# Two graph-attention layers followed by a mixture-of-experts feed-forward block

A Trainium2 kernel in raw Bass, and a series of changes to it. Each change is traced through the code, then its result is given.

The kernel turns the edge list into a dense count matrix `CT`, uses it in a masked softmax for graph attention, and then runs a routed feed-forward block with a shared expert. Each engine has its own program in one block, and only hand-written semaphores order the engines. Values are split into a high and a low half-precision part, and `mm3` multiplies the parts on the tensor engine while the scalar, vector and GpSimd engines make them. `CT` is built in 5 passes of 5 chunks: the vector engine writes one-hots into the four slots of `OR` (`s_or`), the tensor engine accumulates into banks 0 to 4 of `PS` (`s_cm`), and the scalar engine copies each bank out and adds up its counts in `CS` (`s_ce`). If the summed count differs from `TOTAL`, a slower general path rebuilds `CT` through two slots of `OR`, ordered by `s_go` and `s_gu`.

## The inputs

The reference program's inputs, by name, type and shape:

~~~text
x: float32 [1250, 768]
src: int32 [21250]
dst: int32 [21250]
L0_gnn_W1: float32 [768, 2048]
L0_gnn_att_src1: float32 [4, 512]
L0_gnn_att_dst1: float32 [4, 512]
L0_gnn_b1: float32 [2048]
L0_gnn_W2: float32 [2048, 768]
L0_gnn_att_src2: float32 [1, 768]
L0_gnn_att_dst2: float32 [1, 768]
L0_gnn_b2: float32 [768]
L0_ffn_Wr: float32 [768, 8]
L0_ffn_w1: float32 [8, 768, 384]
L0_ffn_w3: float32 [8, 768, 384]
L0_ffn_w2: float32 [8, 384, 768]
L0_ffn_s1: float32 [768, 384]
L0_ffn_s3: float32 [768, 384]
L0_ffn_s2: float32 [384, 768]
~~~

## The kernel

This version passes the check below. Parts that the changes do not touch are left out, as marked.

~~~python
from contextlib import ExitStack
import numpy as np
import concourse.bass as bass
from concourse import mybir
ALU = mybir.AluOpType
ACT = mybir.ActivationFunctionType
AX = mybir.AxisListType
F32 = mybir.dt.float32
F16 = mybir.dt.float16
BF16 = mybir.dt.bfloat16
I32 = mybir.dt.int32
U32 = mybir.dt.uint32
SX = 64.0
SW = 1024.0
SA = 256.0
NEG = -1.0e30
EPS = 1e-5
SLOPE = 0.2
def build(nc, x, src, dst, W1, as1, ad1, b1, W2, as2, ad2, b2, Wr, w1, w3, w2, s1, s3, s2, out):
    N, D = x.shape
    NE = src.shape[0]
    H, C = as1.shape
    E, _, INNER = w1.shape
    T = 125
    NT = N // T
    KD = D // 128
    CH = C // 128
    NCH = H * CH
    KI = INNER // 128
    CAP = -(-N * 2 * 5 // (E * 4))
    SLOTS = CAP + CAP % 2
    SC = SLOTS // 4
    DH = D // 2
    BLK = [(0, 417), (417, 417), (834, 416)]
    assert NT * T == N and NE % T == 0 and SLOTS % 4 == 0
    ET = NE // T
    DC = 50
    NC = N // DC
    GC = 5
    GT = ET // (NC // GC)
    PADT = 4
    MARGIN = 250
    KC = NT * DC
    window = []
    for c in range(GC):
        lo = (c * DC * NE // N - MARGIN) // T
        hi = -(-((c + 1) * DC * NE // N + MARGIN) // T)
        window.append((lo + PADT, hi + PADT))
    assert window[0][0] >= 0 and window[-1][1] <= GT + 2 * PADT
    KT = ET + 2 * PADT
    selfs = [sorted({(c * DC) // T, (c * DC + DC - 1) // T}) for c in range(GC)]
    jobs = [[("e", t) for t in range(*window[c])] + [("s", t) for t in selfs[c]] for c in range(GC)]
    NJ = sum(len(j) for j in jobs)
    KA = KT + NT
    TOTAL = NE + N
    BASE = 16512
    names = [0]
    def at(off, shape, dt):
        names[0] += 1
        return nc.alloc_sbuf_tensor_at(f"sb{names[0]}", list(shape), dt, offset=BASE + off)
    o_ct, o_p, o_h, o_e = 0, 25024, 75040, 116000
    CT = at(o_ct, [T, NT, N], F16)
    P = at(o_p, [T, NT, 2, N], F16)
    OL = at(o_p, [T, KA, T], F16)
    XA = at(o_p, [T, NT, D], F32)
    HB = [at(o_h + b * 20480, [T, NT, 2, C], F16) for b in range(2)]
    ED = at(o_h + 20480, [85, 2, 2, T], I32)
    EF = at(o_h + 20480 + 2048, [85, 2, 2 * T], F32)
    EQ = at(o_h + 20480 + 4096, [85, 2, 2 * T], I32)
    EG = at(o_h + 20480 + 6144, [85, 2, 2 * T], F32)
    EK = at(o_h + 20480 + 8192, [85, 2, 2 * T], F32)
    OR = at(o_h + 20480 + 10240, [T, 4, KC], F16)
    H2 = at(o_h, [T, NT, 2, D + 2], F16)
    HT = [at(o_h + 32000, [128, 2, NCH, T], F16), None]
    o = o_e
    ROW = at(o, [T, 2, N], F32); o += 10016
    TMP = at(o, [T, 3, N], F32)
    W2G = [at(o + 3072 * b, [128, D], F32) for b in range(3)]; o += 15008
    MSK = at(o, [T, 2, N], BF16); o += 5024
    o_w2s = o
    XTR = at(o, [128, 3, 2, KD, T], F16); o += 9024
    W1S = at(o, [128, KD, 2, C], F16); o += 12288
    WST = at(o, [128, 2, D], F32); o += 6144
    YB = at(o, [128, 3, 417], F32)
    VJ = at(o, [128, D], F32); o += 5024
    RB = at(o, [128, 2, 417], F32); o += 3360
    H1O = at(o, [128, 2, 2, N], F16); o += 10016
    RDEN = at(o, [128, N], F32); o += 5024
    AR1 = at(o, [T, 2, 2, C], F32); o += 8192
    JNK = at(o, [T, C], F16); o += 1024
# ... lines 91 to 97 left out
    XN2 = at(0, [T, NT, D], F32)
    X2T = at(30720, [128, 2, KD, N], F16)
    WG = at(60736, [128, 3 * 2304], F32)
    WS = [at(88384 + b * 27648, [128, 2, 3 * 2304], F16) for b in range(2)]
    o_f = 177760
    AB = at(o_f, [128, 2, KI, N], F16); o = o_f + 15008
    AE = [at(o_f + b * 4704, [128, 2, KI, SLOTS], F16) for b in range(2)]
    SG = at(o, [128, 2, 512], F32); o += 4096
    YO = at(o, [SC, 2, D], F32); o += 6144
    assert o <= 203328 and o_w2s + 30720 <= o_f
    IND = at(0, [T, 2, NT, SLOTS], F16)
    XG = at(15680, [SC, 2, D], F32)
    S3T = at(21824, [24, N], BF16)
    O3T = [at(24352 + k * 2528, [24, N], BF16) for k in range(2)]
    XGT = [at(30720 + b * 9408, [128, 2, KD, SLOTS], F16) for b in range(2)]
    JN2 = at(30720 + 20000, [T, N], BF16)
    GR = at(0, [T, 4, D], F32)
    o = 207008
    def small(shape, dt):
        nonlocal o
        size = int(np.prod(shape[1:])) * {F32: 4, I32: 4, U32: 4, F16: 2, BF16: 2}[dt]
        t = at(o, shape, dt)
        o += -(-size // 32) * 32
        assert BASE + o <= 229344, o
        return t
# ... lines 123 to 126 left out
    TRI = small([T, T], F16)
# ... lines 128 to 130 left out
    LG = small([T, NT, E], F32)
# ... lines 132 to 134 left out
    KEY = at(o_k + 1280, [T, KA], F32)
    SLO = at(o_k + 2048, [T, KA], F32)
# ... lines 137 to 140 left out
    AL = small([T, 2, H + 1, NT], F32)
    ALF = small([T, H + 1, NT], F32)
    A2C = small([T, 2 * NT], F32)
    MX = small([T, NT], F32)
    ZZ = small([T, NT], F32)
    MM = small([T, NT], F32)
    AA = small([T, 2, NT], F32)
    TR = small([2 * NT, T], F32)
    CS = small([T, NC], F32)
    flag = small([128, 1], I32)
    QI = small([T, NT], I32)
    SD = small([T, NT], F32)
    def mid(shape, dt):
        nonlocal o
        size = int(np.prod(shape[1:])) * {F32: 4, I32: 4, U32: 4, F16: 2, BF16: 2}[dt]
        t = at(o, shape, dt)
        o += -(-size // 32) * 32
        return t
# ... lines 159 to 162 left out
    OK = [mid([T, NT, E], F32) for _ in range(2)]
    SS = mid([T, NT, E], F32)
    IK = mid([T, 2, NT], F32)
    WK = mid([T, 2, NT], F32)
    CA = mid([T, 3, 2, NT], F32)
    assert o <= o_w2s, (o, o_w2s)
    o = 203328
    OT = [mid([T, NT, E], F16) for _ in range(2)]
    RK = mid([T, 2, NT], F32)
    S3 = mid([T, NT, 24], BF16)
    O3 = [mid([T, NT, 24], BF16) for _ in range(2)]
    IDX = mid([T, 2, NT], U32)
    TOK = mid([SC, 4, E], U32)
    WRS = mid([128, KD, 2, E], F16)
    WRG = mid([128, KD, E], F32)
    MV = mid([T, NT, 2], F32)
    assert o <= 207008, o
    BS = at(o_f, [T, NT, 2, 6], F32)
    BS1 = at(o_h + 20480 + 14336, [T, NT, 2, 6], F32)
    MV1 = at(o_h + 20480 + 15360, [T, NT, 2], F32)
    def dram(name, shape, dt):
        return nc.dram_tensor(name, list(shape), dt, kind="Internal").ap()
    XTD = dram("xt_d", [NT, 128, 2 * KD * T], F16)
    MSKD = dram("mask_d", [NT, T, N], BF16)
    ALD = dram("al_d", [H + 1, NT, T], F32)
    AAD = dram("aa_d", [H + 1, 2 * NT, T], F32)
    H1D = dram("h1_d", [NT, 128, 2, NCH, T], F16)
    XND = dram("xn_d", [N, D], F32)
    YD = dram("y_d", [E * SLOTS, D], F32)
    ctx = ExitStack()
    with ctx:
        PS = ctx.enter_context(nc.psum_tensor("PS", [128, 8, 512], F32))
        PSF = PS[:, :, :].rearrange("p b n -> p (b n)")
        def ps16(dt):
            return PSF.bitcast(dt)
        PH, PB = ps16(F16), ps16(BF16)
        def col16(b, i):
            return 1024 * (b + i // 5) + (T + 1) * (i % 5)
        def blocks16(v, rows, b):
            return v[0:rows, 1024 * b:1024 * b + 2048].rearrange("p (a r) -> p a r", a=2)[
                :, :, 0:5 * (T + 1)].rearrange("p a (i n) -> p a i n", n=T + 1)[:, :, :, 0:T]
        def sem(name):
            return ctx.enter_context(nc.semaphore(name))
# ... lines 206 to 222 left out
        s_wh = sem("weight_hi_made")
        s_wl = sem("weight_slot_used")
        s_arep = sem("attention_vectors_loaded")
        s_proj = sem("projection_done")
        s_hh = sem("h_hi_made")
        s_hl = sem("h_used")
        s_ol = sem("source_onehots_made")
        s_or = sem("pair_onehot_made")
        s_cm = sem("pair_onehot_used")
        s_k2 = sem("keys_advanced")
        s_ce = sem("chunk_kept")
        s_cs = sem("count_sum_made")
        s_ct1 = sem("count_total_made")
        s_flag = sem("count_flag_made")
        s_go = sem("general_onehot_made")
        s_gu = sem("general_onehot_used")
        s_gd = sem("general_chunk_done")
        s_gk = sem("general_chunk_kept")
# ... lines 241 to 315 left out
        s_rr = sem("rank_rows_done")
        s_rk = sem("rank_rows_used")
        s_ind = sem("slots_onehot_made")
        s_tk = sem("token_table_done")
# ... lines 320 to 329 left out
        s_g1 = sem("expert_rows_added")
        s_fin = sem("out_stored")
        block = ctx.enter_context(nc.Block())
        def w1_use(h, k):
            return k if h == 0 else KD + NCH + (h - 1) * KD + k
        def v2_use(ch):
            return KD + ch
        HALF = 2304
        def ffn_weights(n):
            if n == 0:
                return s1, s3, s2
            return w1[n - 1], w3[n - 1], w2[n - 1]
        @block.sync
        def _(sp):
            sp.dma_start(ED[:, 0], src.rearrange("(a q p) -> q a p", a=2, p=T)).then_inc(s_edges, 16)
            sp.dma_start(ED[:, 1], dst.rearrange("(a q p) -> q a p", a=2, p=T)).then_inc(s_edges, 16)
            sp.dma_start(XA[:, :, :], x.rearrange("(i p) d -> p i d", p=T)).then_inc(s_x, 16)
            with nc.allow_non_contiguous_dma(reason="one small column load"):
                sp.dma_start(b1c[:, :], b1.rearrange("(c p) -> p c", p=128)).then_inc(s_b1, 16)
            def load_w(u, view):
                if u >= 2:
                    sp.wait_ge(s_wl, u - 1)
                sp.dma_start(WST[:, u % 2, 0:view.shape[1]], view).then_inc(s_wst[u % 2], 16)
            def load_w1(h):
                load_al(h)
                load_w1_rows(h, range(KD))
            def load_al(h):
                if h >= 2:
                    sp.wait_ge(s_hl, NT * (h - 1))
                sp.dma_start(AR1[:, h % 2, 0, :], as1[h:h + 1, :].to_broadcast([T, C])).then_inc(s_arep, 16)
                sp.dma_start(AR1[:, h % 2, 1, :], ad1[h:h + 1, :].to_broadcast([T, C])).then_inc(s_arep, 16)
            def load_w1_rows(h, ks):
                for k in ks:
                    load_w(w1_use(h, k), W1[128 * k:128 * k + 128, C * h:C * h + C])
            def store_xt(i):
                sp.wait_ge(s_xtl, i + 1)
                sp.dma_start(XTD[i], XTR[:, i % 3].rearrange("p a k n -> p (a k n)")).then_inc(s_xts[i % 3], 16)
            def slot_uses(v):
                return 16 * (v // 3 + 1)
            def load_xt(h, i):
                v = NT + NT * h + i
                if v - 3 < NT:
                    sp.wait_ge(s_xts[v % 3], slot_uses(v - 3))
                else:
                    sp.wait_ge(s_proj, v - 3 - NT + 1)
                if h == 0:
                    sp.wait_ge(s_xts[i % 3], slot_uses(i))
                sp.dma_start(XTR[:, v % 3].rearrange("p a k n -> p (a k n)"), XTD[i]).then_inc(s_xts[v % 3], 16)
            load_al(0)
            load_w1_rows(0, range(2))
            for i in range(NT):
                store_xt(i)
            load_w1_rows(0, range(2, KD))
            for i in range(NT):
                load_xt(0, i)
            for j in range(NT):
                sp.wait_ge(s_mm, j + 1)
                sp.dma_start(MSKD[j], MSK[:, j % 2, :]).then_inc(s_ms[j % 2], 16)
            sp.wait_ge(s_xn, NT)
            sp.dma_start(A2R[:, 0, :], as2.to_broadcast([128, D])).then_inc(s_a2v, 16)
            sp.dma_start(A2R[:, 1, :], ad2.to_broadcast([128, D])).then_inc(s_a2v, 16)
            for ch in range(NCH):
                load_w(v2_use(ch), W2[128 * ch:128 * ch + 128, :])
            def chain_row(h):
                sp.wait_ge(s_alc, h + 1)
                sp.dma_start(ALD[h], TR[0:NT, :]).then_inc(s_ald, 16)
                sp.wait_ge(s_ald, 16 * (h + 1))
                if h:
                    sp.wait_ge(s_p1, NT * h)
                    sp.wait_ge(s_p2, NT * h)
                sp.dma_start(ROW[:, 0, :], ALD[h:h + 1].rearrange("o a n -> o (a n)").to_broadcast([T, N])
                             ).then_inc(s_row, 16)
            def chain_mask(h, js):
                for j in js:
                    n = NT * h + j
                    if n < 2:
                        sp.wait_ge(s_ms[0], 16 * (NT // 2))
                        sp.wait_ge(s_ms[1], 16 * (NT // 2))
                    else:
                        sp.wait_ge(s_mu, n - 1)
                    sp.dma_start(MSK[:, j % 2, :], MSKD[j]).then_inc(s_ml[j % 2], 16)
            def chain_shift(h):
                sp.wait_ge(s_aac, h + 1)
                sp.dma_start(AAD[h], TR[:, :]).then_inc(s_aad, 16)
                sp.wait_ge(s_aad, 16 * (h + 1))
                sp.dma_start(ROW[:, :, :].rearrange("p a n -> p (a n)"),
                             AAD[h:h + 1].rearrange("o a n -> o (a n)").to_broadcast([T, 2 * N])
                             ).then_inc(s_rows, 16)
            def store_h1(h, c):
                g = CH * h + c
                sp.wait_ge(s_y6, 3 * (g + 1))
                for part in range(2):
                    sp.dma_start(H1D[:, :, part, g, :].rearrange("j p n -> p j n"),
                                 H1O[:, g % 2, part, :].rearrange("p (j n) -> p j n", n=T)
                                 ).then_inc(s_h1s[g % 2], 16)
            chain_row(0)
            chain_mask(0, range(NT))
            chain_shift(0)
            load_w1(1)
            for i in range(NT):
                load_xt(1, i)
            for h in range(H):
# ... lines 432 to 437 left out
                if h + 2 < H:
                    load_w1(h + 2)
                store_h1(h, 1)
                if h + 1 < H:
# ... lines 442 to 476 left out
            def load_ffn(n):
                a, b, c = ffn_weights(n)
                if n:
                    sp.wait_ge(s_wgh, 3 * n)
                    sp.wait_ge(s_wgl, 3 * n)
                sp.dma_start(WG[:, 0:HALF].rearrange("p (k i) -> p k i", k=KD),
                             a.rearrange("(k p) i -> p k i", p=128)).then_inc(s_wg, 16)
                sp.dma_start(WG[:, HALF:2 * HALF].rearrange("p (k i) -> p k i", k=KD),
                             b.rearrange("(k p) i -> p k i", p=128)).then_inc(s_wg, 16)
                sp.dma_start(WG[:, 2 * HALF:].rearrange("p (k i) -> p k i", k=KI),
# ... lines 487 to 505 left out
        def _(pool):
            made = [0]
            def link(ins):
                made[0] += 1
                ins.then_inc(s_const, 1)
                pool.wait_ge(s_const, made[0])
# ... lines 512 to 522 left out
            link(nc.gpsimd.memset(SLO[:, 0:KT], -1.0))
            link(nc.gpsimd.iota(SLO[:, KT:KA], [[0, NT]], base=0, channel_multiplier=1,
                                allow_small_or_imprecise_dtypes=True))
            link(nc.gpsimd.iota(MX[:, :], [[T, NT]], base=0, channel_multiplier=1,
# ... lines 527 to 529 left out
            def p_lo(h, i):
                q = NT * h + i
                pool.wait_ge(s_p5, q + 1)
                nc.gpsimd.tensor_tensor(P[:, i, 1, :], TMP[:, q % 3, :], P[:, i, 0, :], ALU.subtract
                                        ).then_inc(s_p6, 1)
# ... lines 535 to 568 left out
            def act_lo(n, dst, src_, hi):
                pool.wait_ge(s_ah, n + 1)
                nc.gpsimd.tensor_tensor(dst, src_, hi, ALU.subtract).then_inc(s_alo, 1)
# ... lines 572 to 575 left out
            def gather(g):
                e, c = divmod(g, 4)
                if g >= 2:
                    pool.wait_ge(s_xgt, g - 1)
                nc.gpsimd.indirect_dma_start(
                    out=XG[:, g % 2, :], out_offset=None, in_=XND[:, :],
                    in_offset=bass.IndirectOffsetOnAxis(ap=TOK[:, c, e:e + 1], axis=0),
                ).then_inc(s_xg[g % 2], 16)
# ... lines 584 to 611 left out
        def _(act):
            A = nc.scalar.activation
            act.wait_ge(s_var, 1)
            A(SD[:, :], MV1[:, :, 1], ACT.Sqrt).then_inc(s_sd, 1)
            for i in range(NT):
                act.wait_ge(s_xT, i + 1)
                if i >= 3:
                    act.wait_ge(s_xts[i % 3], 16 * (i // 3))
                b = 6 - 2 * (i % 2)
                A(XTR[:, i % 3, 0].rearrange("p (a k) n -> p a (k n)", a=2), PS[:, b:b + 2, 0:375],
                  ACT.Copy).then_inc(s_xth, 1)
            def w1_hi(h):
                if h:
                    act.wait_ge(s_proj, NT * h)
                for k in range(KD):
                    u = w1_use(h, k)
                    act.wait_ge(s_wst[u % 2], 16 * (u // 2 + 1))
                    A(W1S[:, k, 0, :], WST[:, u % 2, 0:C], ACT.Copy, scale=SW).then_inc(s_wh, 1)
            def h_hi(h, i):
                act.wait_ge(s_proj, NT * h + i + 1)
                if h >= 2 and i == 0:
                    act.wait_ge(s_att, 5 * (h - 1))
                A(HB[h % 2][:, i, 0, :], PS[0:T, 6 + i % 2, :], ACT.Copy, scale=1.0 / SW).then_inc(s_hh, 1)
            w1_hi(0)
            for i in range(NT):
                h_hi(0, i)
            act.sem_inc(s_ce, 1)
            with act.Fori(0, NC // GC) as g:
                for c in range(GC):
                    act.wait_ge(s_cm, 1 + g * NJ + sum(len(j) for j in jobs[:c + 1]))
                    A(CT[:, :, bass.ds((GC * g + c) * DC, DC)],
                      PS[0:T, c, 0:KC].rearrange("p (i n) -> p i n", n=DC), ACT.Copy,
                      accum_out=CS[:, bass.ds(GC * g + c, 1)]).then_inc(s_ce, 1)
            def p_branch(h, i):
                q = NT * h + i
                if i == 0:
                    act.wait_ge(s_rows, 16 * (h + 1))
                    act.wait_ge(s_al, h + 1)
                if q >= 3:
                    act.wait_ge(s_p6, q - 2)
                A(TMP[:, q % 3, :], ROW[:, 1, :], ACT.Identity, bias=ALF[:, h, i:i + 1]).then_inc(s_p1, 1)
            def p_exp(h, i):
                q = NT * h + i
                act.wait_ge(s_p2, q + 1)
                A(TMP[:, q % 3, :], TMP[:, q % 3, :], ACT.Exp).then_inc(s_p3, 1)
            def p_hi(h, i):
                q = NT * h + i
                act.wait_ge(s_p4, q + 1)
                if i == 0 and 0 < h <= H:
                    act.wait_ge(s_att, 5 * h)
                if q == 0:
                    act.wait_ge(s_ctok, 1)
                A(P[:, i, 0, :], TMP[:, q % 3, :], ACT.Copy).then_inc(s_p5, 1)
            def p_step(h, i):
                if i < NT:
                    p_branch(h, i)
                if 1 <= i <= NT:
                    p_exp(h, i - 1)
                if 2 <= i:
                    p_hi(h, i - 2)
# ... lines 672 to 718 left out
            def h2_hi(j):
                act.wait_ge(s_pj2, j + 1)
                b = 2 * (j % 2)
                A(H2[:, j, 0, 0:D].rearrange("p (a n) -> p a n", a=2), PS[0:T, b:b + 2, 0:DH], ACT.Copy,
                  scale=1.0 / SW).then_inc(s_h2h, 1)
# ... lines 724 to 750 left out
            def silu(n, w):
                act.wait_ge(s_gu2, n + 1)
                if n >= 2:
                    act.wait_ge(s_alo, n - 1)
                A(SG[:, n % 2, 0:w], PS[:, 2 * (n % 2), 0:w], ACT.Silu, scale=1.0 / (SX * SW)).then_inc(s_sg, 1)
            def act_hi(n, dst_, w):
                act.wait_ge(s_gx, n + 1)
                A(dst_, SG[:, n % 2, 0:w], ACT.Copy).then_inc(s_ah, 1)
# ... lines 759 to 765 left out
            def xg_hi(g):
                e, c = divmod(g, 4)
                act.wait_ge(s_xgt, g + 1)
                if c == 0 and e >= 2:
                    act.wait_ge(s_gu2, 9 + KI * (e - 1))
                b = 4 + 2 * (g % 2)
                A(XGT[e % 2][:, 0, :, SC * c:SC * c + SC].rearrange("p (a k) n -> p a k n", a=2),
                  PS[:, b:b + 2, 0:3 * SC].rearrange("p a (k n) -> p a k n", n=SC), ACT.Copy).then_inc(s_xgh, 1)
# ... lines 774 to 798 left out
        def _(dve):
            V = nc.vector
            made = [0]
            def link(ins):
                made[0] += 1
                ins.then_inc(s_dve, 1)
                dve.wait_ge(s_dve, made[0])
# ... lines 806 to 816 left out
            link(V.tensor_copy(MM[:, :], QI[:, :]))
            link(V.scalar_tensor_tensor(KEY[:, KT:KA], MM[:, :], 1000.0 - DC, ZZ[:, :], ALU.mult, ALU.add))
            dve.wait_ge(s_keyT, 1)
            link(V.tensor_copy(KEY[:, PADT:PADT + ET], PS[0:T, 7, 0:ET]))
# ... lines 821 to 833 left out
                V.tensor_scalar(MVt[:, :, 1], MVt[:, :, 1], EPS, None, ALU.add).then_inc(s_v, 1)
                dve.wait_ge(s_d, 1)
                link(V.reciprocal(SD[:, :], SD[:, :]))
                link(V.tensor_scalar(SD[:, :], SD[:, :], SX, None, ALU.mult))
            norm(XA, BS1, MV1, s_x, 16, s_var, s_sd)
            for i in range(NT):
                V.tensor_scalar(XA[:, i, :], XA[:, i, :], MV1[:, i, 0:1], SD[:, i:i + 1], ALU.subtract, ALU.mult
                                ).then_inc(s_xn, 1)
            for i in range(NT):
                dve.wait_ge(s_xth, i + 1)
                b = 6 - 2 * (i % 2)
                V.tensor_tensor(XTR[:, i % 3, 1].rearrange("p (a k) n -> p a (k n)", a=2), PS[:, b:b + 2, 0:375],
                                XTR[:, i % 3, 0].rearrange("p (a k) n -> p a (k n)", a=2), ALU.subtract
                                ).then_inc(s_xtl, 1)
            def w1_lo(h):
                for k in range(KD):
                    u = w1_use(h, k)
                    dve.wait_ge(s_wh, KD * h + k + 1)
                    V.scalar_tensor_tensor(W1S[:, k, 1, :], WST[:, u % 2, 0:C], SW, W1S[:, k, 0, :], ALU.mult,
                                           ALU.subtract).then_inc(s_wl, 1)
            def h_lo(h, i):
                q = NT * h + i
                if i == 0:
                    dve.wait_ge(s_arep, 32 * (h + 1))
                dve.wait_ge(s_hh, q + 1)
                for a in range(2):
                    V.tensor_tensor_reduce(JNK[:, :], PS[0:T, 6 + i % 2, :], AR1[:, h % 2, a, :],
                                           1.0 / (SX * SW), 0.0, ALU.mult, ALU.add, AL[:, a, h, i:i + 1]
                                           ).then_inc(s_dve, 1)
                    made[0] += 1
                    dve.wait_ge(s_dve, made[0])
                V.scalar_tensor_tensor(HB[h % 2][:, i, 1, :], PS[0:T, 6 + i % 2, :], 1.0 / SW,
                                       HB[h % 2][:, i, 0, :], ALU.mult, ALU.subtract).then_inc(s_hl, 1)
            w1_lo(0)
            for i in range(NT):
                h_lo(0, i)
            dve.wait_ge(s_xT, NT)
            with dve.Fori(0, KA // 4) as t:
                for u in range(4):
                    V.tensor_scalar(OL[:, bass.ds(4 * t + u, 1), :], iot[:, :].rearrange("p (o n) -> p o n", o=1),
                                    SLO[:, bass.ds(4 * t + u, 1)], None, ALU.is_equal).then_inc(s_ol, 1)
            with dve.Fori(0, NC // GC) as g:
                n = 0
                for c in range(GC):
                    for kind, t in jobs[c]:
                        col = (t + GT * g) if kind == "e" else (KT + t + 2 * g)
                        if n >= 4:
                            dve.wait_ge(s_cm, g * NJ + n - 2)
                        else:
                            dve.wait_ge(s_cm, g * NJ + 1)
                        V.tensor_scalar(OR[:, n % 4, :], iok[:, :], 1000.0 * c, KEY[:, bass.ds(col, 1)],
                                        ALU.add, ALU.is_equal).then_inc(s_or, 1)
                        n += 1
                dve.wait_ge(s_or, (g + 1) * NJ)
                V.tensor_scalar(KEY[:, :], KEY[:, :], -1000.0 * GC, None, ALU.add).then_inc(s_k2, 1)
                dve.wait_ge(s_k2, g + 1)
            dve.wait_ge(s_ce, 1 + NC)
            V.tensor_reduce(MX[:, 0:1], CS[:, :], AX.X, ALU.add).then_inc(s_cs, 1)
            dve.wait_ge(s_ct1, 1)
            V.tensor_copy(flag[:, :], PS[:, 7, 0:1]).then_inc(s_flag, 1)
            dve.wait_ge(s_flag, 1)
            total = dve.value_load(flag[0:1, 0:1])
            with dve.If(total != TOTAL):
                V.tensor_scalar(KEY[:, :], KEY[:, :], 1000.0 * NC, None, ALU.add).then_inc(s_gk, 1)
                dve.wait_ge(s_gk, 1)
                with dve.Fori(0, NC) as c:
                    with dve.Fori(0, KA // 2) as t:
                        for u in range(2):
                            dve.wait_ge(s_gu, 1 + c * KA + 2 * t + u)
                            V.tensor_scalar(OR[:, u, :], iok[:, :], 0.0, KEY[:, bass.ds(2 * t + u, 1)],
                                            ALU.add, ALU.is_equal).then_inc(s_go, 1)
                    dve.wait_ge(s_gd, c + 1)
                    V.tensor_copy(CT[:, :, bass.ds(c * DC, DC)],
                                  PS[0:T, 5, 0:KC].rearrange("p (i n) -> p i n", n=DC)).then_inc(s_gk, 1)
                    V.tensor_scalar(KEY[:, :], KEY[:, :], -1000.0, None, ALU.add).then_inc(s_gk, 1)
                    dve.wait_ge(s_gk, 2 * c + 3)
            V.tensor_copy(MX[:, 0:1], CS[:, 0:1]).then_inc(s_ctok, 1)
            for j in range(NT):
                dve.wait_ge(s_mt, j + 1)
                if j >= 2:
                    dve.wait_ge(s_ms[j % 2], 16 * (j // 2))
                b = 2 * (j % 3)
                V.tensor_scalar(MSK[:, j % 2, :].rearrange("p (a i n) -> p a i n", a=2, n=T),
                                blocks16(PH, T, b), 0.0, NEG, ALU.is_equal, ALU.mult).then_inc(s_mm, 1)
            dve.wait_ge(s_a2v, 32)
            for ch in range(NCH):
                u = v2_use(ch)
                dve.wait_ge(s_wst[u % 2], 16 * (u // 2 + 1))
                dve.wait_ge(s_wl, u)
                for a in range(2):
                    ins = V.tensor_tensor_reduce(VJ[:, :], WST[:, u % 2, :], A2R[:, a, :], SW, 0.0, ALU.mult,
                                                 ALU.add, V2F[:, ch, a:a + 1])
                    if a == 0:
                        link(ins)
                ins.then_inc(s_wl, 1)
            dve.wait_ge(s_wl, KD + NCH)
            link(V.tensor_copy(V2S[:, :, 0, :], V2F[:, :, :]))
            link(V.tensor_tensor(V2S[:, :, 1, :], V2F[:, :, :], V2S[:, :, 0, :], ALU.subtract))
            link(V.memset(A2C[:, :], 0.0))
            def chain_row(h):
                dve.wait_ge(s_alt, h + 1)
                if h:
                    dve.wait_ge(s_aad, 16 * h)
                V.tensor_copy(TR[0:NT, :], PS[0:NT, 6, 0:T]).then_inc(s_alc, 1)
            def chain_max(h, js):
                if js[0] == 0:
                    dve.wait_ge(s_row, 16 * (h + 1))
                for j in js:
                    n = NT * h + j
                    dve.wait_ge(s_ml[j % 2], 16 * (n // 2 + 1))
                    V.tensor_tensor_reduce(MSK[:, j % 2, :], MSK[:, j % 2, :], ROW[:, 0, :], 1.0, 3.0 * NEG,
                                           ALU.add, ALU.max, MX[:, j:j + 1]).then_inc(s_mu, 1)
            def chain_shift(h):
# ... lines 947 to 953 left out
            def chain_shift_rows(h):
                dve.wait_ge(s_aat, h + 1)
                dve.wait_ge(s_ald, 16 * (h + 1))
                V.tensor_copy(TR[:, :], PS[0:2 * NT, 6, 0:T]).then_inc(s_aac, 1)
            def p_leaky(h, i):
                q = NT * h + i
                dve.wait_ge(s_p1, q + 1)
                V.scalar_tensor_tensor(TMP[:, q % 3, :], ROW[:, 0, :], AL[:, 0, h, i:i + 1], TMP[:, q % 3, :],
                                       ALU.add, ALU.max).then_inc(s_p2, 1)
            def p_count(h, i):
                q = NT * h + i
                dve.wait_ge(s_p3, q + 1)
                V.scalar_tensor_tensor(TMP[:, q % 3, :], TMP[:, q % 3, :], 1.0, CT[:, i, :], ALU.min, ALU.mult
                                       ).then_inc(s_p4, 1)
            def p_step(h, i):
                if i < NT:
                    p_leaky(h, i)
                if 1 <= i <= NT:
                    p_count(h, i - 1)
# ... lines 973 to 995 left out
            def y_elu(h, c, b):
                y = 3 * (CH * h + c) + b
                n = BLK[b][1]
                dve.wait_ge(s_y2, y + 1)
                V.scalar_tensor_tensor(YB[:, y % 3, 0:n], YB[:, y % 3, 0:n], 1.0, RB[:, y % 2, 0:n], ALU.min,
                                       ALU.add).then_inc(s_y3, 1)
            def a2_add(g):
                dve.wait_ge(s_a2, g + 1)
                if g:
                    dve.wait_ge(s_a2r, g)
                V.tensor_tensor(A2C[:, :], A2C[:, :], PS[0:T, 7, 0:2 * NT], ALU.add).then_inc(s_a2r, 1)
# ... lines 1007 to 1048 left out
            def h2_lo(j):
                dve.wait_ge(s_h2h, j + 1)
                b = 2 * (j % 2)
                V.scalar_tensor_tensor(H2[:, j, 1, 0:D].rearrange("p (a n) -> p a n", a=2),
                                       PS[0:T, b:b + 2, 0:DH], 1.0 / SW,
                                       H2[:, j, 0, 0:D].rearrange("p (a n) -> p a n", a=2), ALU.mult,
                                       ALU.subtract).then_inc(s_h2l, 1)
# ... lines 1056 to 1076 left out
            def ffn_lo(n):
                for q in range(3):
                    dve.wait_ge(s_wgh, 3 * n + q + 1)
                    V.scalar_tensor_tensor(WS[n % 2][:, 1, HALF * q:HALF * q + HALF],
                                           WG[:, HALF * q:HALF * q + HALF], SW,
                                           WS[n % 2][:, 0, HALF * q:HALF * q + HALF], ALU.mult, ALU.subtract
                                           ).then_inc(s_wgl, 1)
# ... lines 1084 to 1098 left out
            def gate_up(n, w):
                dve.wait_ge(s_sg, n + 1)
                V.scalar_tensor_tensor(SG[:, n % 2, 0:w], PS[:, 2 * (n % 2) + 1, 0:w], SA / (SX * SW),
                                       SG[:, n % 2, 0:w], ALU.mult, ALU.mult).then_inc(s_gx, 1)
# ... lines 1103 to 1127 left out
                                 ALU.mult))
            link(V.tensor_tensor(SS[:, :, :], SS[:, :, :], LG[:, :, :], ALU.add))
            link(V.tensor_tensor(LG[:, :, :], OK[0][:, :, :], OK[1][:, :, :], ALU.add))
            link(V.tensor_scalar(LG[:, :, :], LG[:, :, :], -1.0, None, ALU.add))
            link(V.tensor_tensor(SS[:, :, :], SS[:, :, :], LG[:, :, :], ALU.add))
            for r in range(2):
                link(V.tensor_copy(S3[:, :, E * r:E * r + E], SS[:, :, :]))
                link(V.tensor_tensor(SS[:, :, :], SS[:, :, :], S3[:, :, E * r:E * r + E], ALU.subtract))
            link(V.memset(CA[:, :, :, :], 0.0))
            V.tensor_copy(S3[:, :, 2 * E:3 * E], SS[:, :, :]).then_inc(s_s3, 1)
            for n in range(9):
                gate_up(n, BLK[n % 3][1])
            for n in range(3):
                dve.wait_ge(s_s3t, n + 1)
                dve.wait_ge(s_xns, 16 * NT)
                dve.wait_ge(s_x2t, NT)
                V.tensor_copy([S3T, O3T[0], O3T[1]][n][:, :].rearrange("p (a j n) -> p a j n", a=2, n=T),
                              blocks16(PB, 24, 2 * n)).then_inc(s_s3c, 1)
            def rank(r):
                j, k = divmod(r, 2)
                t = 3 * (r % 2)
                R = PSF[0:T, 512 * t:512 * t + N]
                own = WK[:, k, j:j + 1]
                dve.wait_ge(s_rr, r + 1)
                if r:
                    dve.wait_ge(s_rk, r)
                if j:
                    V.tensor_scalar(JN2[:, 0:T * j], R[:, 0:T * j], own, None, ALU.is_ge, ALU.add,
                                    accum_out=CA[:, 0, k, j:j + 1]).then_inc(s_dve, 1)
                    made[0] += 1
                    dve.wait_ge(s_dve, made[0])
                link(V.tensor_scalar(JN2[:, T * j:N], R[:, T * j:N], own, None, ALU.is_gt, ALU.add,
                                     accum_out=CA[:, 1, k, j:j + 1]))
                V.scalar_tensor_tensor(JN2[:, 0:T], R[:, T * j:T * j + T], own, TRI[:, :], ALU.is_equal, ALU.mult,
                                       accum_out=CA[:, 2, k, j:j + 1]).then_inc(s_rk, 1)
            def shared_add(j):
                dve.wait_ge(s_sd3, j + 1)
                V.scalar_tensor_tensor(X2[:, j, :].rearrange("p (a n) -> p a n", a=2), PS[0:T, 6:8, 0:DH],
                                       1.0 / (SA * SW), X2[:, j, :].rearrange("p (a n) -> p a n", a=2),
                                       ALU.mult, ALU.add).then_inc(s_sdr, 1)
            dve.wait_ge(s_gu2, 9)
            for j in range(NT):
                rank(2 * j)
                rank(2 * j + 1)
                shared_add(j)
            dve.wait_ge(s_rk, 2 * NT)
            link(V.tensor_tensor(RK[:, :, :], CA[:, 0, :, :], CA[:, 1, :, :], ALU.add))
            link(V.tensor_tensor(RK[:, :, :], RK[:, :, :], CA[:, 2, :, :], ALU.add))
            for k in range(2):
                for j in range(NT):
# ... lines 1178 to 1213 left out
        def _(pe):
            M = nc.tensor.matmul
            def mm3(out_, lhs, rhs, first, last):
                for a, b in ((0, 0), (0, 1), (1, 0)):
                    ins = M(out_, lhs(a), rhs(b), start=first and a + b == 0, stop=last and a == 1)
                return ins
# ... lines 1220 to 1226 left out
            for i in range(NT):
# ... lines 1228 to 1232 left out
                b = 6 - 2 * (i % 2)
                for k in range(KD):
                    ins = nc.tensor.transpose(PS[:, b + k // 3, T * (k % 3):T * (k % 3) + T],
                                              XA[:, i, 128 * k:128 * k + 128], idf[0:T, 0:T])
                ins.then_inc(s_xT, 1)
            def proj(h):
                pe.wait_ge(s_wl, w1_use(h, KD - 1) + 1)
                for i in range(NT):
                    v = NT + NT * h + i
                    pe.wait_ge(s_xts[v % 3], 16 * (v // 3 + 1))
                    if i == 0 and h == 0:
                        pe.wait_ge(s_xtl, NT)
                    if NT * h + i >= 2:
                        pe.wait_ge(s_hl, NT * h + i - 1)
                    if i < 2 and h:
                        pe.wait_ge(s_alc, h)
                        if h >= 2:
                            pe.wait_ge(s_a2r, CH * (h - 1))
                    for k in range(KD):
                        ins = mm3(PS[0:T, 6 + i % 2, :], lambda a: XTR[:, v % 3, a, k, :],
                                  lambda b: W1S[:, k, b, :], k == 0, k == KD - 1)
                    ins.then_inc(s_proj, 1)
            def chain_row(h):
                if h < H:
                    pe.wait_ge(s_hl, NT * (h + 1))
                else:
                    pe.wait_ge(s_al4, 1)
                nc.tensor.transpose(PS[0:NT, 6, 0:T], AL[:, 0, h, :], idf[0:T, 0:T]).then_inc(s_alt, 1)
            def chain_shift(h):
                pe.wait_ge(s_aa, h + 1)
                nc.tensor.transpose(PS[0:2 * NT, 6, 0:T], AA[:, :, :].rearrange("p a i -> p (a i)"),
                                    idf[0:T, 0:T]).then_inc(s_aat, 1)
            proj(0)
            pe.wait_ge(s_ol, KA)
            pe.sem_inc(s_cm, 1)
            pe.sem_inc(s_gu, 1)
            with pe.Fori(0, NC // GC) as g:
                n = 0
                for c in range(GC):
                    pe.wait_ge(s_ce, 1 + GC * g)
                    for q, (kind, t) in enumerate(jobs[c]):
                        col = (t + GT * g) if kind == "e" else (KT + t + 2 * g)
                        pe.wait_ge(s_or, g * NJ + n + 1)
                        ins = M(PS[0:T, c, 0:KC], OL[:, bass.ds(col, 1), :], OR[:, n % 4, :], start=q == 0,
                                stop=q == len(jobs[c]) - 1)
                        ins.then_inc(s_cm, 1)
                        n += 1
            pe.wait_ge(s_cs, 1)
            M(PS[:, 7, 0:1], onesf[:, :], MX[:, 0:1], start=True, stop=True).then_inc(s_ct1, 1)
            pe.wait_ge(s_flag, 1)
            total = pe.value_load(flag[0:1, 0:1])
            with pe.If(total != TOTAL):
                with pe.Fori(0, NC) as c:
                    pe.wait_ge(s_gk, 2 * c + 1)
                    M(PS[0:T, 5, 0:KC], OL[:, 0, :], iok[:, :], start=True, stop=False)
                    with pe.Fori(0, KA // 2) as t:
                        for u in range(2):
                            pe.wait_ge(s_go, c * KA + 2 * t + u + 1)
                            M(PS[0:T, 5, 0:KC], OL[:, bass.ds(2 * t + u, 1), :], OR[:, u, :], start=False,
                              stop=False).then_inc(s_gu, 1)
                    M(PS[0:T, 5, 0:KC], OL[:, 0, :], iok[:, :], start=False, stop=True).then_inc(s_gd, 1)
            pe.wait_ge(s_ctok, 1)
            for j in range(NT):
                if j >= 3:
# ... lines 1297 to 1386 left out
            for i in range(NT):
# ... lines 1388 to 1390 left out
                b = 2 * (i % 2)
                for k in range(KD):
                    ins = nc.tensor.transpose(PS[:, b + k // 3, T * (k % 3):T * (k % 3) + T],
                                              XN2[:, i, 128 * k:128 * k + 128], idf[0:T, 0:T])
# ... lines 1395 to 1397 left out
            for j in range(NT):
                for k in range(KD):
                    ins = mm3(PS[0:T, 7, E * j:E * j + E], lambda a: X2T[:, a, k, T * j:T * j + T],
                              lambda r: WRS[:, k, r, :], k == 0, k == KD - 1)
            ins.then_inc(s_lg, 1)
            def gate_up(n, wb, rhs, w, m):
                if n >= 2:
                    pe.wait_ge(s_gx, n - 1)
                for q in range(2):
                    for k in range(KD):
                        ins = mm3(PS[:, 2 * (n % 2) + q, 0:w],
                                  lambda a: wb[:, a, HALF * q + INNER * k + 128 * m:HALF * q + INNER * k + 128 * m + 128],
                                  lambda r: rhs(r, k), k == 0, k == KD - 1)
                ins.then_inc(s_gu2, 1)
            pe.wait_ge(s_wgl, 3)
# ... lines 1413 to 1421 left out
            def rank_rows(r):
                j, k = divmod(r, 2)
                t = 3 * (r % 2)
                if r >= 2:
                    pe.wait_ge(s_rk, r - 1)
                for lo in range(0, N, 512):
                    w = min(512, N - lo)
# ... lines 1429 to 1431 left out
            def down(lhs, wb, o_):
                for q in range(2):
                    for m in range(KI):
                        ins = mm3(o_(q), lambda a: lhs(a, m),
                                  lambda r: wb[:, r, 2 * HALF + D * m + DH * q:2 * HALF + D * m + DH * q + DH],
                                  m == 0, m == KI - 1)
                return ins
# ... lines 1439 to 1458 left out
            def rows_T(g):
                if g == 0:
                    pe.wait_ge(s_tok, 1)
                    pe.wait_ge(s_rk, 2 * NT)
                pe.wait_ge(s_xg[g % 2], 16 * (g // 2 + 1))
                if g >= 2:
                    pe.wait_ge(s_xgl, 2 * (g - 1))
                b = 4 + 2 * (g % 2)
                for k in range(KD):
                    ins = nc.tensor.transpose(PS[:, b + k // 3, SC * (k % 3):SC * (k % 3) + SC],
                                              XG[:, g % 2, 128 * k:128 * k + 128], idf[0:SC, 0:SC])
# ... lines 1470 to 1491 left out
_INS = ['x', 'src', 'dst', 'L0_gnn_W1', 'L0_gnn_att_src1', 'L0_gnn_att_dst1', 'L0_gnn_b1', 'L0_gnn_W2',
        'L0_gnn_att_src2', 'L0_gnn_att_dst2', 'L0_gnn_b2', 'L0_ffn_Wr', 'L0_ffn_w1', 'L0_ffn_w3', 'L0_ffn_w2',
        'L0_ffn_s1', 'L0_ffn_s3', 'L0_ffn_s2']
_OUTS = [((1250, 768), 'float32')]
def kernel(**inputs):
# ... lines 1497 to 1502 left out
    for name in _INS:
        a = _np.ascontiguousarray(inputs[name])
        arrays[f"in_{name}_dram"] = a
        args.append(nc.dram_tensor(f"in_{name}_dram", a.shape, _mybir.dt.from_np(a.dtype), kind="ExternalInput").ap())
    for i, (shape, dtype) in enumerate(_OUTS):
        dt = _mybir.dt.from_np(_np.dtype(dtype))
        args.append(nc.dram_tensor(f"out_{i}_dram", shape, dt, kind="ExternalOutput").ap())
# ... lines 1510 to 1513 left out
~~~

## The check

Each version is built for the chip and then run in the instruction-level simulator with its race detector on. The run must end, and the outputs must be finite and agree with the reference within bounds. A version can fail by a data race (a PSUM bank conflict among them), a semaphore race, a deadlock, NaN or inf, wrong values, a read of memory that it has not written, or a refusal by the build. The simulator fills memory that was never written with NaN and refuses most reads of bytes that still belong to an earlier tile.

## Change 1, to the kernel above

~~~diff
--- before.py
+++ after.py
@@ -351,15 +351,11 @@
                     sp.wait_ge(s_wl, u - 1)
                 sp.dma_start(WST[:, u % 2, 0:view.shape[1]], view).then_inc(s_wst[u % 2], 16)
             def load_w1(h):
-                load_al(h)
-                load_w1_rows(h, range(KD))
-            def load_al(h):
                 if h >= 2:
                     sp.wait_ge(s_hl, NT * (h - 1))
                 sp.dma_start(AR1[:, h % 2, 0, :], as1[h:h + 1, :].to_broadcast([T, C])).then_inc(s_arep, 16)
                 sp.dma_start(AR1[:, h % 2, 1, :], ad1[h:h + 1, :].to_broadcast([T, C])).then_inc(s_arep, 16)
-            def load_w1_rows(h, ks):
-                for k in ks:
+                for k in range(KD):
                     load_w(w1_use(h, k), W1[128 * k:128 * k + 128, C * h:C * h + C])
             def store_xt(i):
                 sp.wait_ge(s_xtl, i + 1)
@@ -375,11 +371,9 @@
                 if h == 0:
                     sp.wait_ge(s_xts[i % 3], slot_uses(i))
                 sp.dma_start(XTR[:, v % 3].rearrange("p a k n -> p (a k n)"), XTD[i]).then_inc(s_xts[v % 3], 16)
-            load_al(0)
-            load_w1_rows(0, range(2))
+            load_w1(0)
             for i in range(NT):
                 store_xt(i)
-            load_w1_rows(0, range(2, KD))
             for i in range(NT):
                 load_xt(0, i)
             for j in range(NT):
@@ -635,10 +629,9 @@
             w1_hi(0)
             for i in range(NT):
                 h_hi(0, i)
-            act.sem_inc(s_ce, 1)
             with act.Fori(0, NC // GC) as g:
                 for c in range(GC):
-                    act.wait_ge(s_cm, 1 + g * NJ + sum(len(j) for j in jobs[:c + 1]))
+                    act.wait_ge(s_cm, g * NJ + sum(len(j) for j in jobs[:c + 1]))
                     A(CT[:, :, bass.ds((GC * g + c) * DC, DC)],
                       PS[0:T, c, 0:KC].rearrange("p (i n) -> p i n", n=DC), ACT.Copy,
                       accum_out=CS[:, bass.ds(GC * g + c, 1)]).then_inc(s_ce, 1)
@@ -855,13 +848,14 @@
                 q = NT * h + i
                 if i == 0:
                     dve.wait_ge(s_arep, 32 * (h + 1))
-                dve.wait_ge(s_hh, q + 1)
+                dve.wait_ge(s_proj, q + 1)
                 for a in range(2):
                     V.tensor_tensor_reduce(JNK[:, :], PS[0:T, 6 + i % 2, :], AR1[:, h % 2, a, :],
                                            1.0 / (SX * SW), 0.0, ALU.mult, ALU.add, AL[:, a, h, i:i + 1]
                                            ).then_inc(s_dve, 1)
                     made[0] += 1
                     dve.wait_ge(s_dve, made[0])
+                dve.wait_ge(s_hh, q + 1)
                 V.scalar_tensor_tensor(HB[h % 2][:, i, 1, :], PS[0:T, 6 + i % 2, :], 1.0 / SW,
                                        HB[h % 2][:, i, 0, :], ALU.mult, ALU.subtract).then_inc(s_hl, 1)
             w1_lo(0)
@@ -878,16 +872,16 @@
                     for kind, t in jobs[c]:
                         col = (t + GT * g) if kind == "e" else (KT + t + 2 * g)
                         if n >= 4:
-                            dve.wait_ge(s_cm, g * NJ + n - 2)
+                            dve.wait_ge(s_cm, g * NJ + n - 3)
                         else:
-                            dve.wait_ge(s_cm, g * NJ + 1)
+                            dve.wait_ge(s_cm, g * NJ)
                         V.tensor_scalar(OR[:, n % 4, :], iok[:, :], 1000.0 * c, KEY[:, bass.ds(col, 1)],
                                         ALU.add, ALU.is_equal).then_inc(s_or, 1)
                         n += 1
                 dve.wait_ge(s_or, (g + 1) * NJ)
                 V.tensor_scalar(KEY[:, :], KEY[:, :], -1000.0 * GC, None, ALU.add).then_inc(s_k2, 1)
                 dve.wait_ge(s_k2, g + 1)
-            dve.wait_ge(s_ce, 1 + NC)
+            dve.wait_ge(s_ce, NC)
             V.tensor_reduce(MX[:, 0:1], CS[:, :], AX.X, ALU.add).then_inc(s_cs, 1)
             dve.wait_ge(s_ct1, 1)
             V.tensor_copy(flag[:, :], PS[:, 7, 0:1]).then_inc(s_flag, 1)
@@ -899,7 +893,7 @@
                 with dve.Fori(0, NC) as c:
                     with dve.Fori(0, KA // 2) as t:
                         for u in range(2):
-                            dve.wait_ge(s_gu, 1 + c * KA + 2 * t + u)
+                            dve.wait_ge(s_gu, c * KA + 2 * t + u)
                             V.tensor_scalar(OR[:, u, :], iok[:, :], 0.0, KEY[:, bass.ds(2 * t + u, 1)],
                                             ALU.add, ALU.is_equal).then_inc(s_go, 1)
                     dve.wait_ge(s_gd, c + 1)
@@ -919,7 +913,6 @@
             for ch in range(NCH):
                 u = v2_use(ch)
                 dve.wait_ge(s_wst[u % 2], 16 * (u // 2 + 1))
-                dve.wait_ge(s_wl, u)
                 for a in range(2):
                     ins = V.tensor_tensor_reduce(VJ[:, :], WST[:, u % 2, :], A2R[:, a, :], SW, 0.0, ALU.mult,
                                                  ALU.add, V2F[:, ch, a:a + 1])
@@ -1149,8 +1142,6 @@
                 R = PSF[0:T, 512 * t:512 * t + N]
                 own = WK[:, k, j:j + 1]
                 dve.wait_ge(s_rr, r + 1)
-                if r:
-                    dve.wait_ge(s_rk, r)
                 if j:
                     V.tensor_scalar(JN2[:, 0:T * j], R[:, 0:T * j], own, None, ALU.is_ge, ALU.add,
                                     accum_out=CA[:, 0, k, j:j + 1]).then_inc(s_dve, 1)
@@ -1264,12 +1255,10 @@
                                     idf[0:T, 0:T]).then_inc(s_aat, 1)
             proj(0)
             pe.wait_ge(s_ol, KA)
-            pe.sem_inc(s_cm, 1)
-            pe.sem_inc(s_gu, 1)
             with pe.Fori(0, NC // GC) as g:
                 n = 0
                 for c in range(GC):
-                    pe.wait_ge(s_ce, 1 + GC * g)
+                    pe.wait_ge(s_ce, GC * g)
                     for q, (kind, t) in enumerate(jobs[c]):
                         col = (t + GT * g) if kind == "e" else (KT + t + 2 * g)
                         pe.wait_ge(s_or, g * NJ + n + 1)
~~~

The change merges `load_al` and `load_w1_rows` into one `load_w1(0)` ahead of `store_xt`, drops the initial increments of `s_ce`, `s_cm` and `s_gu`, shifts their waits, and alters waits in `h_lo`, the `VJ` loop and `rank`. Two things are to be checked: whether every `s_wl` wait in `load_w1(0)` can be met before any `store_xt` is issued, and whether each `OR` slot's `s_cm` wait covers its last reader.

`load_w` issues uses 0 and 1 at once; from `u` = 2 it waits `sp.wait_ge(s_wl, u - 1)`. The first increments of `s_wl` come from `w1_lo(0)`, which stands on the vector engine behind ten trips of `dve.wait_ge(s_xth, i + 1)`. The scalar engine raises `s_xth`, and at `i` = 3 it waits for 16 on `s_xts[0]`, which the store in `store_xt(0)` supplies. That store is now queued behind all of `load_w1(0)`.

So the sync engine stops at `u` = 2 with `s_wl` at 0, needing 1. The vector engine has 3 of `s_xth` and needs 4. The scalar engine has 0 on `s_xts[0]` and needs 16, from a store the sync engine cannot reach. The circle is closed.

Job `n` reuses the slot of job `n - 4`, whose matmul brings `s_cm` to `g * NJ + n - 3`, so the `OR` waits hold. Dropping `dve.wait_ge(s_wl, u)` leaves the last `VJ` write of one `ch` unordered with the first of the next, and `rank` loses the same cover for `JN2`; both stand behind `w1_lo(0)`, so the deadlock comes first.

Verdict: it deadlocks.

Result: the version deadlocked.

~~~text
DeadlockException: Deadlock detected!
simulate(): machine quiescent with 42 timeline(s) still parked — deadlock:
  core 0 I-1462: parked on SemWait { wait: SyncWait { sync_type: semaphore, id: 115, ant_name: Some("xT_slot0"), wait_mode: sem_ge_imm, wait_value: Some(16), wait_reg: None }, receive_overhead_ns: 8 }
  core 0 I-1464: parked on DeviceAcquire { device: Engine { engine: Activation, component: WAIT_STAGE }, role: OTHER, parts: DeviceParts { mask: 65535, mode: 0 } }
  core 0 I-166: parked on SemWait { wait: SyncWait { sync_type: semaphore, id: 121, ant_name: Some("weight_slot_used"), wait_mode: sem_ge_imm, wait_value: Some(1), wait_reg: None }, receive_overhead_ns: 0 }
[cut]
~~~

## Change 2, to the kernel above

~~~diff
--- before.py
+++ after.py
@@ -635,10 +635,9 @@
             w1_hi(0)
             for i in range(NT):
                 h_hi(0, i)
-            act.sem_inc(s_ce, 1)
             with act.Fori(0, NC // GC) as g:
                 for c in range(GC):
-                    act.wait_ge(s_cm, 1 + g * NJ + sum(len(j) for j in jobs[:c + 1]))
+                    act.wait_ge(s_cm, g * NJ + sum(len(j) for j in jobs[:c + 1]))
                     A(CT[:, :, bass.ds((GC * g + c) * DC, DC)],
                       PS[0:T, c, 0:KC].rearrange("p (i n) -> p i n", n=DC), ACT.Copy,
                       accum_out=CS[:, bass.ds(GC * g + c, 1)]).then_inc(s_ce, 1)
@@ -887,7 +886,7 @@
                 dve.wait_ge(s_or, (g + 1) * NJ)
                 V.tensor_scalar(KEY[:, :], KEY[:, :], -1000.0 * GC, None, ALU.add).then_inc(s_k2, 1)
                 dve.wait_ge(s_k2, g + 1)
-            dve.wait_ge(s_ce, 1 + NC)
+            dve.wait_ge(s_ce, NC)
             V.tensor_reduce(MX[:, 0:1], CS[:, :], AX.X, ALU.add).then_inc(s_cs, 1)
             dve.wait_ge(s_ct1, 1)
             V.tensor_copy(flag[:, :], PS[:, 7, 0:1]).then_inc(s_flag, 1)
@@ -899,7 +898,7 @@
                 with dve.Fori(0, NC) as c:
                     with dve.Fori(0, KA // 2) as t:
                         for u in range(2):
-                            dve.wait_ge(s_gu, 1 + c * KA + 2 * t + u)
+                            dve.wait_ge(s_gu, c * KA + 2 * t + u)
                             V.tensor_scalar(OR[:, u, :], iok[:, :], 0.0, KEY[:, bass.ds(2 * t + u, 1)],
                                             ALU.add, ALU.is_equal).then_inc(s_go, 1)
                     dve.wait_ge(s_gd, c + 1)
@@ -1264,12 +1263,10 @@
                                     idf[0:T, 0:T]).then_inc(s_aat, 1)
             proj(0)
             pe.wait_ge(s_ol, KA)
-            pe.sem_inc(s_cm, 1)
-            pe.sem_inc(s_gu, 1)
             with pe.Fori(0, NC // GC) as g:
                 n = 0
                 for c in range(GC):
-                    pe.wait_ge(s_ce, 1 + GC * g)
+                    pe.wait_ge(s_ce, GC * g)
                     for q, (kind, t) in enumerate(jobs[c]):
                         col = (t + GT * g) if kind == "e" else (KT + t + 2 * g)
                         pe.wait_ge(s_or, g * NJ + n + 1)
~~~

The change removes the initial increments of `s_ce`, `s_cm` and `s_gu` and lowers by one the waits on them, except the two `s_cm` waits before the windowed `OR` writes. Two things are to be checked: whether the `s_gu` wait covers the matmul that last read `OR[:, u, :]`, and whether the waits for `g * NJ + 1` and `g * NJ + n - 2` can be met by matmuls already able to run.

Number the general path's `OR` writes m = `c * KA + 2 * t + u`. Write m goes to slot `u`, last read by matmul m - 2, whose increment brings `s_gu` to m - 1 now that the count starts at 0. The wait for m covers that reader with one to spare, and matmul m - 1 needs `s_go` at m, which write m - 1 gives, and at a chunk's start `s_gk`, which the vector engine has raised before that chunk's writes. That place holds.

In the windowed pass `s_cm` starts at 0 and is raised by `ins.then_inc(s_cm, 1)` on the matmuls. At `g` = 0, `n` = 0 the vector engine executes `dve.wait_ge(s_cm, g * NJ + 1)`, needing 1 before its first `OR` write. The tensor engine passes `pe.wait_ge(s_ce, GC * g)` at 0 and then needs `s_or` at 1 for its first matmul. Only that first `OR` write raises `s_or` to 1.

The vector engine waits for matmul 0, and matmul 0 waits for the vector engine. The scalar engine waits beside them for `len(jobs[0])` matmuls. The later wait, `g * NJ + n - 2`, asks for matmul `n - 3`, whose one-hot would already exist, but it is never reached.

Verdict: it deadlocks.

Result: the version deadlocked.

~~~text
DeadlockException: Deadlock detected!
simulate(): machine quiescent with 17 timeline(s) still parked — deadlock:
  core 0 I-13738: parked on SemWait { wait: SyncWait { sync_type: semaphore, id: 128, ant_name: Some("pair_onehot_used"), wait_mode: sem_ge_reg, wait_value: None, wait_reg: Some("Activation_tmp_1520") }, receive_overhead_ns: 4 }
  core 0 I-13748: parked on SemWait { wait: SyncWait { sync_type: semaphore, id: 128, ant_name: Some("pair_onehot_used"), wait_mode: sem_ge_reg, wait_value: None, wait_reg: Some("DVE_tmp_3034") }, receive_overhead_ns: 11 }
  core 0 I-13796: parked on SemWait { wait: SyncWait { sync_type: semaphore, id: 127, ant_name: Some("pair_onehot_made"), wait_mode: sem_ge_reg, wait_value: None, wait_reg: Some("PE_tmp_5721") }, receive_overhead_ns: 12 }
[cut]
~~~

## Change 3, to the kernel above

~~~diff
--- before.py
+++ after.py
@@ -635,10 +635,9 @@
             w1_hi(0)
             for i in range(NT):
                 h_hi(0, i)
-            act.sem_inc(s_ce, 1)
             with act.Fori(0, NC // GC) as g:
                 for c in range(GC):
-                    act.wait_ge(s_cm, 1 + g * NJ + sum(len(j) for j in jobs[:c + 1]))
+                    act.wait_ge(s_cm, g * NJ + sum(len(j) for j in jobs[:c + 1]))
                     A(CT[:, :, bass.ds((GC * g + c) * DC, DC)],
                       PS[0:T, c, 0:KC].rearrange("p (i n) -> p i n", n=DC), ACT.Copy,
                       accum_out=CS[:, bass.ds(GC * g + c, 1)]).then_inc(s_ce, 1)
@@ -878,16 +877,16 @@
                     for kind, t in jobs[c]:
                         col = (t + GT * g) if kind == "e" else (KT + t + 2 * g)
                         if n >= 4:
-                            dve.wait_ge(s_cm, g * NJ + n - 2)
+                            dve.wait_ge(s_cm, g * NJ + n - 3)
                         else:
-                            dve.wait_ge(s_cm, g * NJ + 1)
+                            dve.wait_ge(s_cm, g * NJ)
                         V.tensor_scalar(OR[:, n % 4, :], iok[:, :], 1000.0 * c, KEY[:, bass.ds(col, 1)],
                                         ALU.add, ALU.is_equal).then_inc(s_or, 1)
                         n += 1
                 dve.wait_ge(s_or, (g + 1) * NJ)
                 V.tensor_scalar(KEY[:, :], KEY[:, :], -1000.0 * GC, None, ALU.add).then_inc(s_k2, 1)
                 dve.wait_ge(s_k2, g + 1)
-            dve.wait_ge(s_ce, 1 + NC)
+            dve.wait_ge(s_ce, NC)
             V.tensor_reduce(MX[:, 0:1], CS[:, :], AX.X, ALU.add).then_inc(s_cs, 1)
             dve.wait_ge(s_ct1, 1)
             V.tensor_copy(flag[:, :], PS[:, 7, 0:1]).then_inc(s_flag, 1)
@@ -899,7 +898,7 @@
                 with dve.Fori(0, NC) as c:
                     with dve.Fori(0, KA // 2) as t:
                         for u in range(2):
-                            dve.wait_ge(s_gu, 1 + c * KA + 2 * t + u)
+                            dve.wait_ge(s_gu, c * KA + 2 * t + u)
                             V.tensor_scalar(OR[:, u, :], iok[:, :], 0.0, KEY[:, bass.ds(2 * t + u, 1)],
                                             ALU.add, ALU.is_equal).then_inc(s_go, 1)
                     dve.wait_ge(s_gd, c + 1)
@@ -1264,12 +1263,10 @@
                                     idf[0:T, 0:T]).then_inc(s_aat, 1)
             proj(0)
             pe.wait_ge(s_ol, KA)
-            pe.sem_inc(s_cm, 1)
-            pe.sem_inc(s_gu, 1)
             with pe.Fori(0, NC // GC) as g:
                 n = 0
                 for c in range(GC):
-                    pe.wait_ge(s_ce, 1 + GC * g)
+                    pe.wait_ge(s_ce, GC * g)
                     for q, (kind, t) in enumerate(jobs[c]):
                         col = (t + GT * g) if kind == "e" else (KT + t + 2 * g)
                         pe.wait_ge(s_or, g * NJ + n + 1)
~~~

The change removes the initial increments of `s_ce`, `s_cm` and `s_gu` and lowers every wait shown on these semaphores by one. Two things are to be checked: whether the waits whose value is zero on the first pass, such as `g * NJ` and `GC * g`, let all three engines start, and whether `g * NJ + n - 3` covers the matmul that last read `OR[:, n % 4, :]`.

At `g` = 0 the vector engine's first four `OR` writes wait for `s_cm` at 0 and go ahead. The tensor engine waits for `s_ce` at 0, then matmul `n` waits for `s_or` at `n + 1`, which write `n` supplies. The scalar engine's first copy waits for `len(jobs[0])`, reached by bank 0's last matmul. In pass `g`, `GC * g` = 5g counts every earlier copy, so all five banks are free, and `g * NJ` counts every earlier matmul; neither depends on anything in the new pass. All three engines start and keep going.

Write `n` reuses the slot of job `n - 4`. With no initial increment, that job's matmul brings `s_cm` to `g * NJ + n - 3`, exactly the count waited for. The TensorE page of the Trainium skill states that matmuls complete in program order, so the count proves that this reader is done.

`dve.wait_ge(s_ce, NC)` now means 25 copies, all columns of `CS`. In the general path, write m waits for m matmuls, and its slot's last reader is matmul m - 2, or for writes 0 and 1 a windowed matmul that the 25 copies waited for, so that path is covered too.

Verdict: it passes the check.

Result: the version passed the check.

## Change 4, to the kernel above

~~~diff
--- before.py
+++ after.py
@@ -899,7 +899,7 @@
                 with dve.Fori(0, NC) as c:
                     with dve.Fori(0, KA // 2) as t:
                         for u in range(2):
-                            dve.wait_ge(s_gu, 1 + c * KA + 2 * t + u)
+                            dve.wait_ge(s_gu, c * KA + 2 * t + u)
                             V.tensor_scalar(OR[:, u, :], iok[:, :], 0.0, KEY[:, bass.ds(2 * t + u, 1)],
                                             ALU.add, ALU.is_equal).then_inc(s_go, 1)
                     dve.wait_ge(s_gd, c + 1)
~~~

The change lowers by one the `s_gu` wait before each `OR` write in the general path, with the initial `pe.sem_inc(s_gu, 1)` kept. Two things are to be checked: whether the count `c * KA + 2 * t + u` proves that the matmul which last read `OR[:, u, :]` has finished, and whether at the start of each chunk no earlier matmul can still be reading `OR`.

Number the general path's `OR` writes m = `c * KA + 2 * t + u`. `pe.sem_inc(s_gu, 1)` makes the count 1 plus the finished matmuls, so a wait for m proves m - 1 of them, numbers 0 to m - 2. The slots alternate, and KA is a multiple of 4, since `pe.wait_ge(s_ol, KA)` is met by `KA // 4` trips of four increments. The last reader of slot `u` is therefore matmul m - 2, just inside the count, because the TensorE page of the Trainium skill has matmuls complete in program order. Writes 0 and 1 need counts 0 and 1, which the initial increment gives.

Before chunk 0, `dve.wait_ge(s_ce, 1 + NC)` has counted all 25 copies, and those waited through `s_cm` for every windowed matmul, so no earlier reader of `OR` remains. Each chunk's `OR` writes are followed by `dve.wait_ge(s_gd, c + 1)`, raised by the closing matmul, which stands behind the chunk's KA readers of `OR`.

Every write thus follows its slot's last reader whichever way the `If` goes; if it is skipped, the altered wait does not execute.

Verdict: it passes the check.

Result: the version passed the check.

## Change 5, to the kernel above

~~~diff
--- before.py
+++ after.py
@@ -1264,12 +1264,10 @@
                                     idf[0:T, 0:T]).then_inc(s_aat, 1)
             proj(0)
             pe.wait_ge(s_ol, KA)
-            pe.sem_inc(s_cm, 1)
-            pe.sem_inc(s_gu, 1)
             with pe.Fori(0, NC // GC) as g:
                 n = 0
                 for c in range(GC):
-                    pe.wait_ge(s_ce, 1 + GC * g)
+                    pe.wait_ge(s_ce, GC * g)
                     for q, (kind, t) in enumerate(jobs[c]):
                         col = (t + GT * g) if kind == "e" else (KT + t + 2 * g)
                         pe.wait_ge(s_or, g * NJ + n + 1)
~~~

The change removes the tensor engine's initial increments of `s_cm` and `s_gu` and lowers its `s_ce` wait by one; the other engines' code is untouched. Two things are to be checked: whether `GC * g`, with `act.sem_inc(s_ce, 1)` counted, proves that bank `c` of `PS` was copied out before its next matmul, and whether the vector and scalar engines' `s_cm` waits can all be met.

`act.sem_inc(s_ce, 1)` still runs, so `s_ce` is 1 plus the finished copies. In pass `g` the tensor engine waits for 5g, which proves 5g - 1 copies. Banks 0 to 3 of the pass before are covered, but its fifth copy, of bank 4, is not, and the same count admits the next matmul into bank 4. That is a fault from `g` = 1 on.

At `g` = 0 something stops earlier. With `pe.sem_inc(s_cm, 1)` gone, `s_cm` starts at 0 and rises only with windowed matmuls. The vector engine's `dve.wait_ge(s_cm, g * NJ + 1)` needs 1 before its first `OR` write. The tensor engine passes its `s_ce` wait for 0 and needs `s_or` at 1 before its first matmul, and that first `OR` write is what would raise it.

So the vector engine waits for the first matmul, the first matmul waits for the vector engine, and both counts stay at 0. The scalar engine waits for `1 + len(jobs[0])` on the same `s_cm`. Pass 0 never gets going, so the bank 4 fault is never met.

Verdict: it deadlocks.

Result: the version deadlocked.

~~~text
DeadlockException: Deadlock detected!
simulate(): machine quiescent with 17 timeline(s) still parked — deadlock:
  core 0 I-13741: parked on SemWait { wait: SyncWait { sync_type: semaphore, id: 128, ant_name: Some("pair_onehot_used"), wait_mode: sem_ge_reg, wait_value: None, wait_reg: Some("Activation_tmp_1521") }, receive_overhead_ns: 4 }
  core 0 I-13751: parked on SemWait { wait: SyncWait { sync_type: semaphore, id: 128, ant_name: Some("pair_onehot_used"), wait_mode: sem_ge_reg, wait_value: None, wait_reg: Some("DVE_tmp_3035") }, receive_overhead_ns: 11 }
  core 0 I-13799: parked on SemWait { wait: SyncWait { sync_type: semaphore, id: 127, ant_name: Some("pair_onehot_made"), wait_mode: sem_ge_reg, wait_value: None, wait_reg: Some("PE_tmp_5724") }, receive_overhead_ns: 12 }
[cut]
~~~
